# Reallocation of the eight PSUM banks: a fourth bank for the edge-sum steps, and a shared bank for the expert tiles' input transposes and results

A Trainium2 kernel in raw Bass, reviewed for correctness before it was run.

## The reference

~~~python
import numpy as np
import jax
import jax.numpy as jnp
def _softmax(x, axis=-1):
    return jax.nn.softmax(x, axis=axis)
def _gelu(x):
    return jax.nn.gelu(x, approximate=True)
def _silu(x):
    return jax.nn.silu(x)
def _sigmoid(x):
    return jax.nn.sigmoid(x)
def _layernorm(x, axis=-1, eps=1e-05):
    m = jnp.mean(x, axis=axis, keepdims=True)
    v = jnp.var(x, axis=axis, keepdims=True)
    return (x - m) / jnp.sqrt(v + eps)
def _scatter_add(tgt, idx, src, axis=0):
    return tgt.at[idx].add(src)
def _segment_sum(src, seg, n):
    return jax.ops.segment_sum(src, seg, n)
kernel_name = 'mk_gnn_ffn_d1_gnn_r8_42f988'
def setup_inputs(seed: int=0):
    np.random.seed(seed)
    _w = jnp.asarray
    def _rec_inputs():
        import jax
        import jax.numpy as jnp
        _gk = jax.random.key(seed)
        x = -0.0006008 + 1.001 * jax.random.normal(jax.random.fold_in(_gk, 1), (6250, 256), jnp.float32)
        src = jax.random.randint(jax.random.fold_in(_gk, 2), (100000,), 0, 6250, jnp.int32)
        dst = jax.random.randint(jax.random.fold_in(_gk, 3), (100000,), 0, 6250, jnp.int32)
        _o = jnp.argsort(dst, stable=True)
        src = src[_o]
        dst = dst[_o]
        return (x, src, dst)
    x, src, dst = _rec_inputs()
    def _L0_gnn_setup():
        import jax, jax.numpy as jnp
        import numpy as np
        N_NODES = 1250
        key = jax.random.key(seed)
        k1, k2, k3, k4 = jax.random.split(key, 4)
        h = jax.random.normal(k1, (N_NODES, 256), dtype=jnp.float32)
        edge_index = jax.random.randint(k2, (2, 40000), 0, N_NODES, dtype=jnp.int64)
        W = jax.random.normal(k3, (256, 512), dtype=jnp.float32) * (1.0 / np.sqrt(512.0))
        b = jax.random.normal(k4, (256,), dtype=jnp.float32) * 0.01
        return {'h': h, 'edge_index': edge_index, 'W': W, 'b': b}
    _L0_gnn_all = _L0_gnn_setup()
    _L0_gnn_in = {k: v for k, v in _L0_gnn_all.items() if k in ('W', 'b')}
    del _L0_gnn_all
    def _L0_ffn_setup():
        import jax, jax.numpy as jnp
        import numpy as np
        E = 8
        K = 2
        D = 256
        H = 512
        DOUT = 256
        EPS = 1e-05
        key = jax.random.key(seed)
        ks = jax.random.split(key, 9)
        s = 0.02
        return {'x': jax.random.normal(ks[0], (4, 1024, D), jnp.float32), 'gamma': 1.0 + 0.05 * jax.random.normal(ks[1], (D,), jnp.float32), 'beta': 0.05 * jax.random.normal(ks[2], (D,), jnp.float32), 'Wr': 0.01 * jax.random.normal(ks[3], (D, E), jnp.float32), 'br': jnp.zeros((E,), jnp.float32), 'W1': s * jax.random.normal(ks[4], (E, D, H), jnp.float32), 'b1': s * jax.random.normal(ks[5], (E, H), jnp.float32), 'W2': s * jax.random.normal(ks[6], (E, H, DOUT), jnp.float32), 'b2': s * jax.random.normal(ks[7], (E, DOUT), jnp.float32)}
    _L0_ffn_all = _L0_ffn_setup()
    _L0_ffn_in = {k: v for k, v in _L0_ffn_all.items() if k in ('gamma', 'beta', 'Wr', 'br', 'W1', 'b1', 'W2', 'b2')}
    del _L0_ffn_all
    return {'x': x, 'src': src, 'dst': dst, 'L0_gnn_W': _L0_gnn_in['W'], 'L0_gnn_b': _L0_gnn_in['b'], 'L0_ffn_gamma': _L0_ffn_in['gamma'], 'L0_ffn_beta': _L0_ffn_in['beta'], 'L0_ffn_Wr': _L0_ffn_in['Wr'], 'L0_ffn_br': _L0_ffn_in['br'], 'L0_ffn_W1': _L0_ffn_in['W1'], 'L0_ffn_b1': _L0_ffn_in['b1'], 'L0_ffn_W2': _L0_ffn_in['W2'], 'L0_ffn_b2': _L0_ffn_in['b2']}
def reference(x, src, dst, L0_gnn_W, L0_gnn_b, L0_ffn_gamma, L0_ffn_beta, L0_ffn_Wr, L0_ffn_br, L0_ffn_W1, L0_ffn_b1, L0_ffn_W2, L0_ffn_b2):
    import jax
    import jax.numpy as jnp
    def _L0_gnn_ref(h, edge_index, W, b):
        import jax, jax.numpy as jnp
        import numpy as np
        N_NODES = 1250
        src, dst = (edge_index[0], edge_index[1])
        n = h.shape[0]
        msg_sum = jax.ops.segment_sum(h[src], dst, num_segments=n)
        deg = jax.ops.segment_sum(jnp.ones_like(src, dtype=h.dtype), dst, num_segments=n)
        agg = msg_sum / jnp.maximum(deg, 1.0)[:, None]
        h_total = jnp.concatenate([h, agg], axis=1)
        return h_total @ W.T + b
    def _L0_ffn_ref(x, gamma, beta, Wr, br, W1, b1, W2, b2):
        import jax, jax.numpy as jnp
        import numpy as np
        E = 8
        K = 2
        D = 256
        H = 512
        DOUT = 256
        EPS = 1e-05
        mu = jnp.mean(x, axis=-1, keepdims=True)
        var = jnp.mean(jnp.square(x - mu), axis=-1, keepdims=True)
        xn = (x - mu) * jax.lax.rsqrt(var + EPS) * gamma + beta
        logits = jnp.einsum('bsd,de->bse', xn, Wr) + br
        top_vals, top_idx = jax.lax.top_k(logits, K)
        w = jax.nn.softmax(top_vals, axis=-1)
        w_full = jnp.einsum('bsk,bske->bse', w, jax.nn.one_hot(top_idx, E, dtype=w.dtype))
        y = jnp.zeros(x.shape[:-1] + (DOUT,), x.dtype)
        for e in range(E):
            h = jax.nn.gelu(jnp.einsum('bsd,dh->bsh', xn, W1[e]) + b1[e], approximate=False)
            y_e = jnp.einsum('bsh,hd->bsd', h, W2[e]) + b2[e]
            y = y + y_e * w_full[..., e, None]
        return y
    edge_index = jnp.stack([src, dst])
    x = x + _L0_gnn_ref(_layernorm(x, axis=-1), edge_index, L0_gnn_W, L0_gnn_b)
    x = x + _L0_ffn_ref(_layernorm(x, axis=-1)[None], L0_ffn_gamma, L0_ffn_beta, L0_ffn_Wr, L0_ffn_br, L0_ffn_W1, L0_ffn_b1, L0_ffn_W2, L0_ffn_b2)[0]
    return x
_drawn_inputs = setup_inputs
def setup_inputs(seed=0):
    import zlib
    import numpy as np
    out = dict(_drawn_inputs(seed))
    spreads = {'L0_ffn_br': (0.0, 0.1)}
    factors = {'L0_gnn_b': 7.441,
     'L0_ffn_gamma': 7.443,
     'L0_ffn_beta': 6.444,
     'L0_ffn_b1': 8.0,
     'L0_ffn_b2': 5.237}
    for name, (base, spread) in spreads.items():
        noise = np.random.default_rng([zlib.crc32(name.encode()), seed]).standard_normal(out[name].shape)
        drawn = base * np.exp(spread * noise) if base else spread * noise
        out[name] = jnp.asarray(drawn.astype(out[name].dtype))
    for name, factor in factors.items():
        out[name] = (out[name] * factor).astype(out[name].dtype)
    return out
~~~

## The kernel before

This version passed the check below.

Parts that the change does not touch are left out, as marked.

~~~python
import concourse.bass as bass
from concourse import mybir
F32 = mybir.dt.float32
BF16 = mybir.dt.bfloat16
I32 = mybir.dt.int32
U32 = mybir.dt.uint32
ALU = mybir.AluOpType
ACT = mybir.ActivationFunctionType
AX_X = mybir.AxisListType.X
ds = bass.ds
P = 128
EPS = 1e-5
class Signal:
    def __init__(self, nc, name):
        self.sem = nc.alloc_semaphore(name)
    def up(self, instruction):
        instruction.then_inc(self.sem, 1)
    def wait(self, engine, item=0):
        if item >= 0:
            engine.wait_ge(self.sem, item + 1)
class Own:
    def __init__(self, nc, name, engine):
        self.sem, self.engine, self.count = nc.alloc_semaphore(name), engine, 0
# ... lines 24 to 31 left out
def build(nc, x, src, dst, gnn_w, gnn_b, gamma, beta, wr, br, w1, b1, w2, b2, out):
    pe, dve, act, pool, sp = nc.tensor, nc.vector, nc.scalar, nc.gpsimd, nc.sync
    N, D = x.shape
    (E,) = src.shape
    X, _, H = w1.shape
    DO = w2.shape[2]
    DC, HC = D // P, H // P
    NT = -(-N // P)
    ET = -(-E // P)
    TAIL = N - (NT - 1) * P
    LB = 7
    NLB = NT // LB
    assert NT == LB * NLB and D == 256 and DO == D and H == 512 and X == 8
    SPR = 17
    STEPS = ET + NT - 1
    CELLS = SPR * NT
    assert CELLS - SPR < STEPS <= CELLS
    RING = SPR
    HALF = 9
    LINE = 20
    GB = 7
    GS = CELLS // GB
    assert GS * GB == CELLS and GS <= P
    FIRSTS = ET - 1
    TABLE = ET + 1
    FULL_ROWS, REST = E // P, E % P
    assert FULL_ROWS == ET - 1 and REST
    NOWHERE = 2 * NT * P
    WHOLE = 512 // SPR * SPR
    GW = D + 1
    BANKS = 3
    YB = 7
    AHEAD = 15
    FETCH = 6
    PACE = 7
    SIZES = [6, 6, 6, 5, 5, 5, 4, 3, 3, 2, 2, 1, 1]
    BATCHES = [(sum(SIZES[:b]), sum(SIZES[:b + 1])) for b in range(len(SIZES))]
    BM = max(hi - lo for lo, hi in BATCHES)
    NB = len(BATCHES)
    assert BATCHES[-1][1] == NT and SIZES[-1] == 1
    ROW = D + 4
    QUEUE = (NT + 2) * P
    IDLE = X * QUEUE
    TRASH = IDLE + P
    QROWS = TRASH + 2 * P
    ALL_TILES = (2 * N + X * (P - 1)) // P
    SHORT = 2 * (NT * P - N) + X * (P - 1)
    UPTO = [0] + [max(0, -(-(2 * P * hi - SHORT) // P)) for _, hi in BATCHES[:-1]] + [ALL_TILES]
    JB = max(UPTO[b + 1] - UPTO[b] for b in range(NB))
    LISTED = [sum(-(-(UPTO[a + 1] - UPTO[a]) // 4) * 4 for a in range(b)) for b in range(NB + 1)]
    QT = LISTED[NB]
    OUT_ROWS = out.shape[0]
    assert OUT_ROWS >= N + P and OUT_ROWS >= NT * P
    def sb(name, shape, dt=F32):
        return nc.alloc_sbuf_tensor(name, shape, dt)
    def sem(name):
        return nc.alloc_semaphore(name)
    h_rows = nc.dram_tensor("h_rows", (NT * P, D), F32).ap()
    x_rows = nc.dram_tensor("x_rows", (NT * P, D), F32).ap()
    comb = nc.dram_tensor("comb", (TABLE, 2 * P), I32).ap()
    queue = nc.dram_tensor("queue", (QROWS, ROW), F32).ap()
    def at(base, offset, *shape):
# ... lines 94 to 99 left out
        if len(shape) == 3:
            v = v.rearrange("p (a b c) -> p a b c", a=shape[0], b=shape[1])
        return v, offset + n
    slot_row = sb("slot_row", [1, NT, LINE], I32)
    region = sb("region", [P, X * DC * H + X * HC * DO])
    acc = sb("acc", [P, NT, GW])
    work = sb("work", [P, RING * GW + SPR * P])
    expert_buf = sb("expert_buf", [P, 2 * (ROW + D + H) + DC * H + YB * DO])
    pay = sb("pay", [P, 2, BM, ROW])
    rel = sb("rel", [P, CELLS], BF16)
    srcs = sb("srcs", [P, CELLS], I32)
    b2_bc = sb("b2_bc", [P, X, DO])
    wgt = sb("wgt", [P, 2 * DC, D])
    own = sb("own", [P, 2, D])
# ... lines 114 to 158 left out
    w1_sb, o = at(region, 0, X, DC, H)
    w2_sb, o = at(region, o, X, HC, DO)
    wflat = work[:, :]
    fst_i, o = at(wflat, 0, FIRSTS)
# ... lines 163 to 197 left out
    assert o <= 2 * BM * ROW
    grow, o = at(wflat, 0, RING, GW)
    hot, o = at(wflat, o, SPR, P)
    qrow, xt, gel, ysb = [None] * 2, [None] * 2, [None] * 2, [None] * YB
    o = 0
    for h in range(2):
        qrow[h], o = at(eflat, o, ROW)
        xt[h], o = at(eflat, o, D)
        gel[h], o = at(eflat, o, H)
    w1_now, o = at(eflat, o, DC, H)
    for h in range(YB):
        ysb[h], o = at(eflat, o, DO)
    b1_sb = gel[0][0:X, :]
    beta_at = at(gel[1], 0, DC, X * X)[0]
    psum = [nc.alloc_psum_tensor(f"psum{n}", [P, 512], F32) for n in range(8)]
    STEP_BANKS, PAIR, ROUTE, XT, HID, Y = psum[0:3], psum[3], psum[4], psum[5], psum[6], psum[7]
    s_fst, s_dst, s_src, s_pads, s_gw, s_small, s_tail = (sem(n) for n in ("s_fst", "s_dst", "s_src", "s_pads", "s_gw", "s_small", "s_tail"))
    s_x = [sem(f"s_x{b}") for b in range(NLB)]
    s_hst = [sem("s_hst0"), sem("s_hst1")]
    s_tab, s_xrows, s_w1, s_w2 = sem("s_tab"), sem("s_xrows"), sem("s_w1"), sem("s_w2")
    got = [sem(f"got{k}") for k in range(RING)]
    s_own = sem("s_own")
    s_out = [sem(f"s_out{b}") for b in range(NB)]
    s_sent = [sem(f"s_sent{b}") for b in range(NB)]
    s_pad, s_zero, s_b1 = sem("s_pad"), sem("s_zero"), sem("s_b1")
    s_row = [sem("s_row0"), sem("s_row1")]
    s_add = sem("s_add")
    iotas, pads_up, tail_up, consts_up, fst_up, diag_up, less_up, ind_up, coef_up = (
        Signal(nc, n) for n in ("iotas", "pads_up", "tail_up", "consts_up", "fst_up", "diag_up", "less_up", "ind_up", "coef_up"))
    spread, wgt_t, ranked, placed = (Signal(nc, n) for n in ("spread", "wgt_t", "ranked", "placed"))
    eidx_up, rows_up, wgt_up, step_cols = (Signal(nc, n) for n in ("eidx_up", "rows_up", "wgt_up", "step_cols"))
# ... lines 229 to 234 left out
    lt_up, lt_cp, lg_up, dif_up, ex_up, both_up, rank_up, rank_cp, place_up, total_up, list_up = (
        Signal(nc, n) for n in ("lt_up", "lt_cp", "lg_up", "dif_up", "ex_up", "both_up", "rank_up", "rank_cp", "place_up", "total_up", "list_up"))
    beta_up, br_mm, b1_mm, b1_up, b1_t, b1_cp, w1_up, wr_up, padrow_up, zeros_up = (
        Signal(nc, n) for n in ("beta_up", "br_mm", "b1_mm", "b1_up", "b1_t", "b1_cp", "w1_up", "wr_up", "padrow_up", "zeros_up"))
    qt_up, xt_up, w1c_up, hid_up, gel_up, y_up, row_up, yb_up, ys_up = (
        Signal(nc, n) for n in ("qt_up", "xt_up", "w1c_up", "hid_up", "gel_up", "y_up", "row_up", "yb_up", "ys_up"))
    d_own, a_own, g_own = Own(nc, "d_own", dve), Own(nc, "a_own", act), Own(nc, "g_own", pool)
    def ends(t):
        return [r for r in range(NT) if (r + 1) * STEPS // NT - 1 == t]
    def slot_batch(r):
        return next(b for b in range(NB) if r < BATCHES[b][1])
    GROUPS = [g for b, (lo, hi) in enumerate(BATCHES) for g in ((b, lo, hi - 1), (b, hi - 1, hi)) if g[1] < g[2]]
    def closes(t):
        return [g for g, (_, _, hi) in enumerate(GROUPS) if hi * STEPS // NT - 1 == t]
    def logits_at(t):
        return [r for _, lo, hi in GROUPS for r in range(lo, hi) if hi * STEPS // NT - 1 + 13 + 2 * (r - lo) == t]
    def size(b):
        return BATCHES[b][1] - BATCHES[b][0]
    def after(b, n):
        return BATCHES[b][1] * STEPS // NT - 1 + n
    CHOICE = [after(b, 16) for b in range(NB)]
    RANKS = [t + 2 for t in CHOICE]
    PLACES = [t + 4 for t in CHOICE]
    LISTS = [t + 7 for t in CHOICE]
    SCATTER = [t + AHEAD if t + AHEAD < STEPS else max(t + 3, STEPS) for t in PLACES]
    begin_at = []
    for b in range(NB):
        t = SCATTER[b] + 2 * size(b) + 7
        for j in range(UPTO[b], UPTO[b + 1]):
            if begin_at:
                t = max(t, begin_at[-1] + (PACE if begin_at[-1] + PACE < STEPS else 3))
            begin_at.append(t)
    SENT_AT = [t + 10 + AHEAD if t + 10 + AHEAD < STEPS else max(t + 11, STEPS) for t in begin_at]
    END = SENT_AT[-1] + 2
    def begins(t):
        return [j for j in range(ALL_TILES) if begin_at[j] == t]
    def batch_of(j):
        return next(b for b in range(NB) if j < UPTO[b + 1])
    def cell(j):
        return LISTED[batch_of(j)] + j - UPTO[batch_of(j)]
    def experts(engine, name, b):
        n = UPTO[b + 1] - UPTO[b]
        regs = [engine.alloc_register(f"{name}{b}_{i}") for i in range(n)]
        engine.load(regs, ew_i[0:1, LISTED[b]:LISTED[b] + n])
        return [engine.snap(g, donate=True, min_val=0, max_val=X - 1) for g in regs]
    def banks(j):
        return psum[0:3] if begin_at[j] >= STEPS and j % 2 else psum[5:8]
    def before(j):
        return max((i for i in range(j) if banks(i)[0] is banks(j)[0]), default=-1)
    def sync_head():
        pads_up.wait(sp)
        sp.dma_start(comb[FULL_ROWS:ET, REST:P], pad_d[0:1, REST:P]).then_inc(s_pads, 16)
        sp.dma_start(comb[FULL_ROWS:ET, P + REST:2 * P], pad_s[0:1, REST:P]).then_inc(s_pads, 16)
        sp.dma_start(comb[ET:TABLE, 0:P], pad_d[0:1, :]).then_inc(s_pads, 16)
        sp.dma_start(comb[ET:TABLE, P:2 * P], pad_s[0:1, :]).then_inc(s_pads, 16)
        for b in range(NLB):
            t0, t1 = b * LB, min((b + 1) * LB, NT - 1)
            sp.dma_start(xall[:, t0:t1, :], x[t0 * P:t1 * P, :].rearrange("(t p) d -> p t d", p=P)).then_inc(s_x[b], 16)
        tail_up.wait(sp)
        sp.dma_start(xall[0:TAIL, NT - 1, :], x[(NT - 1) * P:N, :]).then_inc(s_tail, 16)
        for b in range(NLB):
            h_up.wait(sp, b)
            sp.dma_start(h_rows[b * LB * P:(b + 1) * LB * P, :].rearrange("(t p) d -> p t d", p=P), hst[b % 2]).then_inc(s_hst[b % 2], 16)
        for b in range(NLB):
            sp.dma_start(x_rows[b * LB * P:(b + 1) * LB * P, :].rearrange("(t p) d -> p t d", p=P), xall[:, b * LB:(b + 1) * LB, :]).then_inc(s_xrows, 16)
    def sync_stream():
        rows_up.wait(sp)
        src_t.wait(sp, 1)
        sp.dma_start(b1_sb, b1).then_inc(s_b1, 16)
        zeros_up.wait(sp)
        sp.dma_start(out[NT * P:NT * P + P, :], xn_t[:, :]).then_inc(s_zero, 16)
        for t in range(-1, END):
# ... lines 307 to 310 left out
            for e in range(X):
                if t == 12 + 6 * e:
                    sp.dma_start(w1_sb[:, e, :, :], w1[e].rearrange("(c p) h -> p c h", p=P)).then_inc(s_w1, 16)
                if t == 64 + 6 * e:
                    sp.dma_start(w2_sb[:, e, :, :], w2[e].rearrange("(k p) o -> p k o", p=P)).then_inc(s_w2, 16)
            if t == 114:
                sp.dma_start(b2_bc[:, :, :], b2.unsqueeze(0).broadcast_to([P, X, DO])).then_inc(s_w2, 16)
            for r in [0] if t == -1 else [q + 1 for q in ends(t - 9) if q + 1 < NT]:
                x1_up.wait(sp, r - 1)
                row = sp.value_load(base_row[0:1, r:r + 1], min_val=0, max_val=(NT - 1) * P)
                sp.dma_start(own[:, 0, :], h_rows[ds(row, P), :]).then_inc(s_own, 16)
                sp.dma_start(own[:, 1, :], x_rows[ds(row, P), :]).then_inc(s_own, 16)
            for r in ends(t - 9):
                x1_up.wait(sp, r)
                row = sp.value_load(base_row[0:1, r:r + 1], min_val=0, max_val=(NT - 1) * P)
                b = next(b for b in range(NB) if r < BATCHES[b][1])
                sp.dma_start(out[ds(row, P), :], acc[:, r, 0:D]).then_inc(s_out[b], 16)
            if t == 40:
                padrow_up.wait(sp)
                sp.dma_start(queue[IDLE:IDLE + P, :], padrow[:, :]).then_inc(s_pad, 16)
            if t == LISTS[NB - 2] + 2:
# ... lines 332 to 334 left out
                for g in starts:
                    row = sp.snap(g, donate=True, min_val=0, max_val=IDLE - 2 * P)
                    sp.dma_start(queue[ds(row, 2 * P), :].rearrange("(a p) d -> p a d", p=P),
                                 padrow[:, :].unsqueeze(1).broadcast_to([P, 2, ROW])).then_inc(s_pad, 16)
            for j in begins(t + FETCH):
                h, b = j % 2, batch_of(j)
# ... lines 341 to 347 left out
                row = sp.value_load(off_i[0:1, cell(j):cell(j) + 1], min_val=0, max_val=IDLE)
                sp.dma_start(qrow[h], queue[ds(row, P), :]).then_inc(s_row[h], 16)
        sp.wait_ge(s_add, 16 * ALL_TILES)
        for b, (lo, hi) in enumerate(BATCHES):
            sp.wait_ge(s_out[b], 16 * (hi - lo))
    def scalar_head():
        act.dma_start(fst_i[0:1, :], dst[P:E:P].unsqueeze(0), allow_slow_non_contiguous=True).then_inc(s_fst, 16)
        full = FULL_ROWS * P
        act.dma_start(comb[0:FULL_ROWS, 0:P], dst[0:full].rearrange("(a b) -> a b", b=P)).then_inc(s_dst, 16)
# ... lines 357 to 360 left out
        act.dma_start(gb_row[:, :], gnn_b.unsqueeze(0)).then_inc(s_small, 16)
        act.dma_start(gam[:, :], gamma.rearrange("(c p) -> p c", p=P), allow_slow_non_contiguous=True).then_inc(s_small, 16)
        act.dma_start(bet[:, :], beta.rearrange("(c p) -> p c", p=P), allow_slow_non_contiguous=True).then_inc(s_small, 16)
        act.dma_start(wr_sb[:, :, :], wr.rearrange("(c p) e -> p c e", p=P)).then_inc(s_small, 16)
        act.dma_start(br_row[:, :], br.unsqueeze(0)).then_inc(s_small, 16)
        for b in range(NLB):
            ln_var.wait(act, b)
# ... lines 368 to 378 left out
    def scalar_stream():
        expert = {}
        for t in range(END):
# ... lines 382 to 384 left out
            for r in ends(t - 4):
                pair_up.wait(act, r)
                prod_up.wait(act, r - 1)
                pair_cp.up(act.copy(pair_t[:, :], PAIR[:, :]))
            if t == 105:
                b1_t.wait(act)
                b1_cp.up(act.copy(b1_col[:, :], HID[:, 0:HC * X]))
            if 106 <= t < 106 + 3 * X and t % 3 == 106 % 3:
                for c in range(DC):
                    i = act.activation(w1_sb[:, (t - 106) // 3, c, :], w1_sb[:, (t - 106) // 3, c, :], ACT.Identity, scale=gam[:, c:c + 1])
                w1_up.up(i)
            for g in closes(t - 10):
# ... lines 397 to 400 left out
            for g in closes(t - 12):
# ... lines 402 to 405 left out
                for r in range(lo, hi):
                    n = r - BATCHES[b][0]
                    xn_up.up(act.activation(pay[:, b % 2, n, 0:D], acc[:, r, 0:D], ACT.Identity, bias=nm[:, n:n + 1], scale=rr[:, n:n + 1]))
            for r in logits_at(t):
                lt_up.wait(act, r)
                lg_up.wait(act, r - 1)
                if r == 0:
                    act.wait_ge(s_zero, 16)
                lt_cp.up(act.copy(xn_t[:, :], ROUTE[:, 0:D]))
            for b in range(NB):
                if CHOICE[b] + 1 != t:
                    continue
                dif_up.wait(act, b)
                n = BATCHES[b][1] - BATCHES[b][0]
                ex_up.up(act.activation(half[:, 0:n], dif[:, 0:n], ACT.Tanh, scale=0.5))
            for j in begins(t):
                if j == 0:
                    w1_up.wait(act, X - 1)
                if j in UPTO:
                    list_up.wait(act, batch_of(j))
                    expert[batch_of(j)] = experts(act, "a", batch_of(j))
                hid_up.wait(act, j - 1)
                e = expert[batch_of(j)][j - UPTO[batch_of(j)]]
                w1c_up.up(act.copy(w1_now, w1_sb[:, ds(e, 1), :, :].rearrange("p a c h -> p (a c) h")))
                qt_up.wait(act, j)
                xt_up.up(act.copy(xt[j % 2], banks(j)[0][:, 0:D]))
            for j in begins(t - 3):
                hid_up.wait(act, j)
                y_up.wait(act, j - 2)
                e = expert[batch_of(j)][j - UPTO[batch_of(j)]]
                for k in range(HC):
                    i = act.activation(gel[j % 2][:, k * P:(k + 1) * P], banks(j)[1][:, k * P:(k + 1) * P], ACT.Gelu, bias=b1_col[:, ds(e + k * X, 1)])
                gel_up.up(i)
            for j in begins(t - 8):
                yb_up.wait(act, j)
                ys_up.up(act.activation(ysb[j % YB], ysb[j % YB], ACT.Identity, scale=wcol[:, j % YB:j % YB + 1]))
    def gpsimd_head():
        pool.iota(iota_i, [[1, CELLS]], channel_multiplier=0)
        pool.iota(pcol_i[:, :], [[0, 1]], channel_multiplier=1)
        pool.iota(step_i[:, :], [[GS, GB]], channel_multiplier=1)
        iotas.up(pool.iota(qbase_i[:, :], [[QUEUE, X]], channel_multiplier=0))
        acc_zero.up(pool.memset(acc[:, :, :], 0.0))
        eidx_up.wait(pool)
        pool.wait_ge(s_dst, 16)
        pool.wait_ge(s_src, 16)
        pool.wait_ge(s_pads, 16 * 6)
        for g in range(GB):
            pool.indirect_dma_start(tab_i[0:GS, g, :], None, comb, bass.IndirectOffsetOnAxis(e_idx[0:GS, g:g + 1], 0)).then_inc(s_tab, 16)
    def gpsimd_stream():
# ... lines 455 to 458 left out
        for t in range(END):
            if t < STEPS:
                summed.wait(pool, t - RING)
                pool.indirect_dma_start(grow[:, t % RING, 0:D], None, h_rows,
                                        bass.IndirectOffsetOnAxis(srcs[:, t:t + 1], 0)).then_inc(got[t % RING], 16)
            for b in range(NB):
                for n in range(2 * size(b)):
                    if t == SCATTER[b] + n:
# ... lines 467 to 470 left out
                        pool.indirect_dma_start(queue, bass.IndirectOffsetOnAxis(place_i[:, b % 2, n % 2, n // 2:n // 2 + 1], 0),
                                                pay[:, b % 2, n // 2, :], None).then_inc(s_sent[b], 16)
            for j in [i for i in range(ALL_TILES) if SENT_AT[i] == t]:
                b = batch_of(j)
                if j in UPTO:
# ... lines 476 to 479 left out
                if j:
                    pool.wait_ge(s_add, 16 * j)
                pool.indirect_dma_start(out, bass.IndirectOffsetOnAxis(tok_idx[:, j % YB:j % YB + 1], 0), ysb[j % YB], None,
                                        compute_op=ALU.add).then_inc(s_add, 16)
    def tensor_head():
        consts_up.wait(pe)
        fst_up.wait(pe)
        pe.matmul(psum[0][0:NT, 0:512], ones[0:1, 0:NT], fst_f[0:1, 0:512], start=True, stop=True)
        spread.up(pe.matmul(psum[1][0:NT, 0:FIRSTS - 512], ones[0:1, 0:NT], fst_f[0:1, 512:FIRSTS], start=True, stop=True))
        pe.wait_ge(s_gw, 16)
        for c in range(2 * DC):
# ... lines 491 to 494 left out
        diag_up.wait(pe)
        spread.up(pe.matmul(psum[2][0:NT, 0:NT], ones[0:NT, 0:NT], diag[0:NT, 0:NT], start=True, stop=True))
        less_up.wait(pe)
        ranked.up(pe.matmul(psum[3][0:NT, 0:2], less[0:NT, 0:NT], counts[0:NT, 0:2], start=True, stop=True))
        ind_up.wait(pe)
        for g in range(GB):
            i = pe.matmul(psum[6][0:GS, 2 * g:2 * g + 2], ind[0:NT, g * GS:(g + 1) * GS], coef[0:NT, :], start=True, stop=True)
        placed.up(i)
        pe.matmul(psum[0][0:1, 0:WHOLE], rank48[0:NT, 0:1], ind[0:NT, 0:WHOLE], start=True, stop=True)
        pe.matmul(psum[1][0:1, 0:CELLS - WHOLE], rank48[0:NT, 0:1], ind[0:NT, WHOLE:CELLS], start=True, stop=True)
        placed.up(pe.matmul(psum[7][:, 0:NT], coef[0:NT, 1:2].broadcast_to([NT, P]), order[0:NT, 0:NT], start=True, stop=True))
        wgt_up.wait(pe)
        rows_up.wait(pe)
        for g in range(GB):
            dst_f.wait(pe, g)
            i = pe.transpose(psum[4 + g // 4][:, (g % 4) * GS:(g % 4 + 1) * GS], tab_f[0:GS, g, 0:P], ident[0:GS, 0:GS])
            if g in (3, GB - 1):
                dst_t.up(i)
        for g in range(GB):
            src_f.wait(pe, g)
            i = pe.transpose(psum[6 + g // 4][:, (g % 4) * GS:(g % 4 + 1) * GS], tab_f[0:GS, g, P:2 * P], ident[0:GS, 0:GS])
            if g in (3, GB - 1):
                src_t.up(i)
    def tensor_stream():
# ... lines 519 to 522 left out
        for t in range(END):
            if t < STEPS:
                r, k = divmod(t, SPR)
                pe.wait_ge(got[t % RING], 16 * (t // RING + 1))
                if k in (0, HALF):
                    hot_up.wait(pe, 2 * r + (k == HALF))
                added.wait(pe, t - BANKS)
                summed.up(pe.matmul(STEP_BANKS[t % BANKS][:, 0:GW], hot[:, k, :], grow[:, t % RING, :], start=True, stop=True))
            for r in ends(t - 3):
                agg_up.wait(pe, r)
                pe.wait_ge(s_own, 32 * (r + 1))
                x1_up.wait(pe, r - 1)
                for c in range(DC):
                    pe.transpose(PAIR[:, c * P:(c + 1) * P], own[:, 0, c * P:(c + 1) * P], ident[:, :])
                for c in range(DC):
                    i = pe.transpose(PAIR[:, D + c * P:D + (c + 1) * P], acc[:, r, c * P:(c + 1) * P], ident[:, :])
                pair_up.up(i)
            for r in ends(t - 6):
                pair_cp.wait(pe, r)
                for c in range(2 * DC):
                    pe.matmul(PAIR[:, 0:D], pair_t[:, c * P:(c + 1) * P], wgt[:, c, :], start=(c == 0), stop=False)
                prod_up.up(pe.matmul(PAIR[:, 0:D], ones[0:1, :], gb_row[0:1, :], start=False, stop=True))
            if t == 85:
                beta_up.wait(pe)
                for c in range(DC):
                    pe.matmul(XT[:, 0:X], bet[:, c:c + 1].broadcast_to([P, P]), wr_sb[:, c, :], start=(c == 0), stop=False)
                br_mm.up(pe.matmul(XT[:, 0:X], ones[0:1, :], br_row[0:1, :], start=False, stop=True))
            if 87 <= t < 87 + X:
                e = t - 87
                pe.wait_ge(s_w1, 16 * X)
                for c in range(DC):
                    i = pe.matmul(Y[0:X, :], beta_at[:, c, e * X:(e + 1) * X], w1_sb[:, e, c, :],
                                  start=(e == 0 and c == 0), stop=(e == X - 1 and c == DC - 1))
                if e == X - 1:
                    b1_mm.up(i)
            if t == 101:
                b1_up.wait(pe)
                for k in range(HC):
                    i = pe.transpose(HID[:, k * X:(k + 1) * X], b1_sb[:, k * P:(k + 1) * P], ident[0:X, 0:X])
                b1_t.up(i)
            for r in logits_at(t):
                b = slot_batch(r)
                xn_up.wait(pe, r)
                lt_cp.wait(pe, r - 1)
                if r == BATCHES[b][0]:
                    rank_cp.wait(pe, b - 1)
                    wr_up.wait(pe)
                for c in range(DC):
                    i = pe.transpose(ROUTE[:, c * P:(c + 1) * P], pay[:, b % 2, r - BATCHES[b][0], c * P:(c + 1) * P], ident[:, :])
                lt_up.up(i)
            for r in logits_at(t - 1):
                n = r - BATCHES[slot_batch(r)][0]
                lt_cp.wait(pe, r)
                for c in range(DC):
                    i = pe.matmul(ROUTE[:, D + n * X:D + (n + 1) * X], xn_t[:, c * P:(c + 1) * P], wr_sb[:, c, :],
                                  start=(c == 0), stop=(c == DC - 1))
                lg_up.up(i)
            for b in range(NB):
                if t != RANKS[b]:
                    continue
                n = size(b)
                both_up.wait(pe, b)
                rk = ROUTE[:, 320:320 + n * X].rearrange("p (a b) -> p a b", a=n)
                pe.matmul(rk, tri_b[:, :], both[:, 0:n, :], start=True, stop=True)
                for j in range(n - 1):
                    pe.matmul(rk[:, j + 1:n, :], ones_b[:, :], both[:, j:j + 1, :].broadcast_to([P, n - 1 - j, X]),
                              start=False, stop=True, skip_group_check=True)
                rank_up.up(pe.matmul(ROUTE[:, 384:384 + n * X].rearrange("p (a b) -> p a b", a=n), ones_b[:, :], both[:, 0:n, :], start=True, stop=True))
            for j in begins(t - 3):
                w1c_up.wait(pe, j)
                xt_up.wait(pe, j)
                gel_up.wait(pe, before(j))
                for k in range(HC):
                    units = slice(k * P, (k + 1) * P)
                    for c in range(DC):
                        i = pe.matmul(banks(j)[1][:, units], w1_now[:, c, units], xt[j % 2][:, c * P:(c + 1) * P],
                                      start=(c == 0), stop=(c == DC - 1))
                hid_up.up(i)
            for j in begins(t):
                pe.wait_ge(s_row[j % 2], 16 * (j // 2 + 1))
                xt_up.wait(pe, before(j))
                if begin_at[j] >= STEPS:
                    added.wait(pe, STEPS - 1)
                if j == 0:
                    b1_cp.wait(pe)
                for c in range(DC):
                    i = pe.transpose(banks(j)[0][:, c * P:(c + 1) * P], qrow[j % 2][:, c * P:(c + 1) * P], ident[:, :])
                qt_up.up(i)
            for j in begins(t - 6):
                if j == 0:
                    pe.wait_ge(s_w2, 16 * (X + 1))
                if j in UPTO:
                    list_up.wait(pe, batch_of(j))
                    expert[batch_of(j)] = experts(pe, "p", batch_of(j))
                e = expert[batch_of(j)][j - UPTO[batch_of(j)]]
                gel_up.wait(pe, j)
                yb_up.wait(pe, before(j))
                for k in range(HC):
                    i = pe.matmul(banks(j)[2][:, 0:DO], gel[j % 2][:, k * P:(k + 1) * P],
                                  w2_sb[:, ds(e, 1), k, :].rearrange("p a o -> p (a o)"), start=(k == 0), stop=(k == HC - 1))
                y_up.up(i)
    def tile_stats(b):
        dve.wait_ge(s_x[b], 16)
        if b == NLB - 1:
            dve.wait_ge(s_tail, 16)
        for j in range(LB):
            i = dve.bn_stats(stats[:, j, :], xall[:, b * LB + j, :])
        d_own.then(i)
        for j in range(LB):
            i = dve.bn_aggr(mvh[:, b * LB + j, :], stats[:, j, :])
        d_own.then(i)
        ln_var.up(dve.tensor_scalar(sd[:, b, :], mvh[:, b * LB:(b + 1) * LB, 1], EPS, None, ALU.add))
    def tile_scales(b):
        r = rstd[:, b * LB:(b + 1) * LB]
# ... lines 637 to 639 left out
    def vector_head():
        dve.memset(pad_s, 0)
        pads_up.up(dve.memset(pad_d, NOWHERE))
        tail_up.up(dve.memset(xall[96:P, NT - 1, :], 0.0))
        dve.memset(ones[:, :], 1.0)
        dve.memset(ones_b[:, :], 1.0)
        dve.memset(counts[:, :], 1.0)
# ... lines 647 to 653 left out
        dve.tensor_scalar(tri_b[:, :], iota[:, :], pcol[:, 0:1], None, ALU.is_gt)
        i = dve.tensor_scalar(ident[:, :], iota[:, :], pcol[:, 0:1], None, ALU.is_equal)
        d_own.up(i)
        consts_up.up(dve.memset(zcol[:, :], 0.0))
# ... lines 658 to 662 left out
        for b_, below in ((0, below_lo), (1, below_hi)):
            dve.tensor_scalar(below[0:NT, 0:512], psum[0][0:NT, 0:512], bound[0:NT, b_:b_ + 1], None, ALU.is_lt)
            i = dve.tensor_scalar(below[0:NT, 512:FIRSTS], psum[1][0:NT, 0:FIRSTS - 512], bound[0:NT, b_:b_ + 1], None, ALU.is_lt)
        d_own.then(i)
        dve.tensor_reduce(lohi[0:NT, 0:1], below_lo[0:NT, :], AX_X, ALU.add)
# ... lines 668 to 670 left out
        d_own.then(dve.scalar_tensor_tensor(sort_key[0:NT, :], counts[0:NT, 0:1], 64.0, pcol[0:NT, :], ALU.mult, ALU.add))
        diag_up.up(dve.tensor_scalar(diag[0:NT, 0:NT], ident[0:NT, 0:NT], sort_key[0:NT, 0:1], None, ALU.mult))
        tile_scales(0)
        tile_stats(1)
# ... lines 675 to 803 left out
    def vector_stream():
# ... lines 805 to 818 left out
        for t in range(END):
            r, k = divmod(t, SPR)
            if t < STEPS:
                if k == 0:
                    slot_of = [dve.alloc_register(f"slot{r}_{q}") for q in range(SPR)]
                    dve.load(slot_of, slot_row[0:1, r:r + 1, 0:SPR].rearrange("p a k -> p (a k)"))
                    summed.wait(dve, t - 1)
                    one_hot(HALF, SPR - HALF, t + HALF)
                slot = dve.snap(slot_of[k], donate=True, min_val=0, max_val=NT - 1)
                sums = acc[:, ds(slot, 1), :].rearrange("p a c -> p (a c)")
                summed.wait(dve, t)
                added.wait(dve, t - 1)
                added.up(dve.tensor_tensor(sums, sums, STEP_BANKS[t % BANKS][:, 0:GW], ALU.add))
                if k == HALF - 1 and r + 1 < NT:
                    one_hot(0, HALF, (r + 1) * SPR)
            for r in ends(t):
                added.wait(dve, t)
                d_own.then(dve.tensor_scalar(rdeg[:, r:r + 1], acc[:, r, D:GW], 1.0, None, ALU.max))
                deg_up.up(dve.reciprocal(rdeg[:, r:r + 1], rdeg[:, r:r + 1]))
            for r in ends(t - 8):
                prod_up.wait(dve, r)
                dve.wait_ge(s_own, 32 * (r + 1))
                x1_up.up(dve.tensor_tensor(acc[:, r, 0:D], PAIR[:, 0:D], own[:, 1, :], ALU.add))
                x1_up.wait(dve, r)
                d_own.then(dve.bn_stats(stats[:, 0, :], acc[:, r, 0:D]))
# ... lines 844 to 849 left out
            for g in closes(t - 11):
                b, lo, hi = GROUPS[g]
                cols = slice(lo - BATCHES[b][0], hi - BATCHES[b][0])
                sd_up.wait(dve, g)
                xn_up.wait(dve, BATCHES[b][0] - 1)
                d_own.then(dve.reciprocal(rr[:, cols], sd2[:, cols]))
                rr_up.up(dve.scalar_tensor_tensor(nm[:, cols], mv[:, lo:hi, 0], -1.0, rr[:, cols], ALU.mult, ALU.mult))
            if t == 30:
                dve.wait_ge(s_small, 16 * 5)
                d_own.then(dve.memset(beta_at[:, :, :], 0.0))
                for c in range(DC):
                    i = dve.tensor_copy(beta_at[:, c, 0:X * X:X + 1], bet[:, c:c + 1].broadcast_to([P, X]))
                beta_up.up(i)
            if t == 87:
                br_mm.wait(dve)
                dve.tensor_copy(br_bc[:, :], XT[:, 0:X])
                for c in range(DC):
                    i = dve.tensor_scalar(wr_sb[:, c, :], wr_sb[:, c, :], gam[:, c:c + 1], None, ALU.mult)
                wr_up.up(i)
            if t == 97:
                b1_mm.wait(dve)
                dve.wait_ge(s_b1, 16)
                b1_up.up(dve.tensor_tensor(b1_sb, b1_sb, Y[0:X, :], ALU.add))
            for b in range(NB):
                if t == CHOICE[b]:
                    route_choice(b)
                if t == PLACES[b]:
                    route_places(b)
                if t == LISTS[b]:
                    tile_list(b)
            for j in begins(t - 1):
                h = j % 2
                dve.wait_ge(s_row[h], 16 * (j // 2 + 1))
                y = j % YB
                if j >= YB:
                    dve.wait_ge(s_add, 16 * (j - YB + 1))
                dve.tensor_copy(tok_idx[:, y:y + 1], qrow[h][:, D:D + 1])
                d_own.then(dve.tensor_scalar(wcol[:, y:y + 1], qrow[h][:, D + 1:D + 2], eq_[:, cell(j):cell(j) + 1], qrow[h][:, D + 2:D + 3], ALU.is_equal, ALU.mult))
                row_up.up(dve.tensor_scalar(wcol[:, y:y + 1], wcol[:, y:y + 1], qrow[h][:, D + 3:D + 4], None, ALU.add))
            for j in begins(t - 7):
                if j in UPTO:
                    expert[batch_of(j)] = experts(dve, "v", batch_of(j))
                e = expert[batch_of(j)][j - UPTO[batch_of(j)]]
                y_up.wait(dve, j)
                row_up.wait(dve, j)
                yb_up.up(dve.tensor_tensor(ysb[j % YB], banks(j)[2][:, 0:DO], b2_bc[:, ds(e, 1), :].rearrange("p a o -> p (a o)"), ALU.add))
    sync_head()
    scalar_head()
    gpsimd_head()
    tensor_head()
    vector_head()
    sync_stream()
    scalar_stream()
    gpsimd_stream()
    tensor_stream()
    vector_stream()
_INS = ['x', 'src', 'dst', 'L0_gnn_W', 'L0_gnn_b', 'L0_ffn_gamma', 'L0_ffn_beta', 'L0_ffn_Wr', 'L0_ffn_br',
        'L0_ffn_W1', 'L0_ffn_b1', 'L0_ffn_W2', 'L0_ffn_b2']
def kernel(**inputs):
    import numpy as _np
    import concourse.bacc as _bacc
    from concourse import mybir as _mybir
    from concourse.bass_utils import run_bass_kernel_spmd as _run
    nc = _bacc.Bacc("TRN2", target_bir_lowering=False, num_devices=1)
    arrays, args = {}, []
    for name in _INS:
        a = _np.ascontiguousarray(inputs[name])
        arrays[f"in_{name}_dram"] = a
        args.append(nc.dram_tensor(f"in_{name}_dram", a.shape, _mybir.dt.from_np(a.dtype), kind="ExternalInput").ap())
    n, d = inputs['x'].shape
    rows = (-(-n // P) + 1) * P
    args.append(nc.dram_tensor("out_dram", (rows, d), _mybir.dt.float32, kind="ExternalOutput").ap())
    build(nc, *args)
    r = _run(nc, [arrays], core_ids=[0])
    return r.results[0]["out_dram"][:n]
~~~

## The change

The edge-sum stream gets a fourth PSUM bank, so TensorE can run one more step ahead of VectorE's additions. To free that bank, an expert tile's transposed input and its output share one bank, `TURN`, as column halves while the stream runs. Each tile's output matmul moves to its own schedule `y_at`, which, within a batch, places it after the next tile's transpose. Once the steps are over, odd tiles use the released step banks 0 and 1 for transpose and hidden layer, and results go to banks 2 and 3.

~~~diff
--- before.py
+++ after.py
@@ -58,9 +58,9 @@
     assert FULL_ROWS == ET - 1 and REST
     NOWHERE = 2 * NT * P
     WHOLE = 512 // SPR * SPR
     GW = D + 1
-    BANKS = 3
+    BANKS = 4
     YB = 7
     AHEAD = 15
     FETCH = 6
     PACE = 7
@@ -209,9 +209,9 @@
         ysb[h], o = at(eflat, o, DO)
     b1_sb = gel[0][0:X, :]
     beta_at = at(gel[1], 0, DC, X * X)[0]
     psum = [nc.alloc_psum_tensor(f"psum{n}", [P, 512], F32) for n in range(8)]
-    STEP_BANKS, PAIR, ROUTE, XT, HID, Y = psum[0:3], psum[3], psum[4], psum[5], psum[6], psum[7]
+    STEP_BANKS, PAIR, ROUTE, TURN, HID = psum[0:4], psum[4], psum[5], psum[6], psum[7]
     s_fst, s_dst, s_src, s_pads, s_gw, s_small, s_tail = (sem(n) for n in ("s_fst", "s_dst", "s_src", "s_pads", "s_gw", "s_small", "s_tail"))
     s_x = [sem(f"s_x{b}") for b in range(NLB)]
     s_hst = [sem("s_hst0"), sem("s_hst1")]
     s_tab, s_xrows, s_w1, s_w2 = sem("s_tab"), sem("s_xrows"), sem("s_w1"), sem("s_w2")
@@ -263,12 +263,17 @@
         for j in range(UPTO[b], UPTO[b + 1]):
             if begin_at:
                 t = max(t, begin_at[-1] + (PACE if begin_at[-1] + PACE < STEPS else 3))
             begin_at.append(t)
-    SENT_AT = [t + 10 + AHEAD if t + 10 + AHEAD < STEPS else max(t + 11, STEPS) for t in begin_at]
+    y_at = []
+    for t in begin_at:
+        y_at.append(max(t + (9 if t < STEPS else 6), y_at[-1] + 1 if y_at else 0))
+    SENT_AT = [t + 4 + AHEAD if t + 4 + AHEAD < STEPS else max(t + 5, STEPS) for t in y_at]
     END = SENT_AT[-1] + 2
     def begins(t):
         return [j for j in range(ALL_TILES) if begin_at[j] == t]
+    def results(t):
+        return [j for j in range(ALL_TILES) if y_at[j] == t]
     def batch_of(j):
         return next(b for b in range(NB) if j < UPTO[b + 1])
     def cell(j):
         return LISTED[batch_of(j)] + j - UPTO[batch_of(j)]
@@ -276,12 +281,24 @@
         n = UPTO[b + 1] - UPTO[b]
         regs = [engine.alloc_register(f"{name}{b}_{i}") for i in range(n)]
         engine.load(regs, ew_i[0:1, LISTED[b]:LISTED[b] + n])
         return [engine.snap(g, donate=True, min_val=0, max_val=X - 1) for g in regs]
-    def banks(j):
-        return psum[0:3] if begin_at[j] >= STEPS and j % 2 else psum[5:8]
-    def before(j):
-        return max((i for i in range(j) if banks(i)[0] is banks(j)[0]), default=-1)
+    def in_tail(j):
+        return begin_at[j] >= STEPS
+    def turned(j):
+        return psum[0] if in_tail(j) and j % 2 else TURN
+    def hidden(j):
+        return psum[1] if in_tail(j) and j % 2 else HID
+    def result(j):
+        return TURN[:, D:2 * D] if not in_tail(j) else psum[2 if j % 2 else 3][:, 0:D]
+    def result_bank(j):
+        return TURN if not in_tail(j) else psum[2 if j % 2 else 3]
+    def turned_before(bank, n):
+        return max((i for i in range(n) if turned(i) is bank), default=-1)
+    def hidden_before(j):
+        return max((i for i in range(j) if hidden(i) is hidden(j)), default=-1)
+    def result_before(bank, t):
+        return max((i for i in range(ALL_TILES) if result_bank(i) is bank and y_at[i] < t), default=-1)
     def sync_head():
         pads_up.wait(sp)
         sp.dma_start(comb[FULL_ROWS:ET, REST:P], pad_d[0:1, REST:P]).then_inc(s_pads, 16)
         sp.dma_start(comb[FULL_ROWS:ET, P + REST:2 * P], pad_s[0:1, REST:P]).then_inc(s_pads, 16)
@@ -427,17 +444,17 @@
                 hid_up.wait(act, j - 1)
                 e = expert[batch_of(j)][j - UPTO[batch_of(j)]]
                 w1c_up.up(act.copy(w1_now, w1_sb[:, ds(e, 1), :, :].rearrange("p a c h -> p (a c) h")))
                 qt_up.wait(act, j)
-                xt_up.up(act.copy(xt[j % 2], banks(j)[0][:, 0:D]))
+                xt_up.up(act.copy(xt[j % 2], turned(j)[:, 0:D]))
             for j in begins(t - 3):
                 hid_up.wait(act, j)
                 y_up.wait(act, j - 2)
                 e = expert[batch_of(j)][j - UPTO[batch_of(j)]]
                 for k in range(HC):
-                    i = act.activation(gel[j % 2][:, k * P:(k + 1) * P], banks(j)[1][:, k * P:(k + 1) * P], ACT.Gelu, bias=b1_col[:, ds(e + k * X, 1)])
+                    i = act.activation(gel[j % 2][:, k * P:(k + 1) * P], hidden(j)[:, k * P:(k + 1) * P], ACT.Gelu, bias=b1_col[:, ds(e + k * X, 1)])
                 gel_up.up(i)
-            for j in begins(t - 8):
+            for j in results(t - 2):
                 yb_up.wait(act, j)
                 ys_up.up(act.activation(ysb[j % YB], ysb[j % YB], ACT.Identity, scale=wcol[:, j % YB:j % YB + 1]))
     def gpsimd_head():
         pool.iota(iota_i, [[1, CELLS]], channel_multiplier=0)
@@ -544,15 +561,15 @@
                 prod_up.up(pe.matmul(PAIR[:, 0:D], ones[0:1, :], gb_row[0:1, :], start=False, stop=True))
             if t == 85:
                 beta_up.wait(pe)
                 for c in range(DC):
-                    pe.matmul(XT[:, 0:X], bet[:, c:c + 1].broadcast_to([P, P]), wr_sb[:, c, :], start=(c == 0), stop=False)
-                br_mm.up(pe.matmul(XT[:, 0:X], ones[0:1, :], br_row[0:1, :], start=False, stop=True))
+                    pe.matmul(TURN[:, 0:X], bet[:, c:c + 1].broadcast_to([P, P]), wr_sb[:, c, :], start=(c == 0), stop=False)
+                br_mm.up(pe.matmul(TURN[:, 0:X], ones[0:1, :], br_row[0:1, :], start=False, stop=True))
             if 87 <= t < 87 + X:
                 e = t - 87
                 pe.wait_ge(s_w1, 16 * X)
                 for c in range(DC):
-                    i = pe.matmul(Y[0:X, :], beta_at[:, c, e * X:(e + 1) * X], w1_sb[:, e, c, :],
+                    i = pe.matmul(HID[0:X, :], beta_at[:, c, e * X:(e + 1) * X], w1_sb[:, e, c, :],
                                   start=(e == 0 and c == 0), stop=(e == X - 1 and c == DC - 1))
                 if e == X - 1:
                     b1_mm.up(i)
             if t == 101:
@@ -590,36 +607,38 @@
                 rank_up.up(pe.matmul(ROUTE[:, 384:384 + n * X].rearrange("p (a b) -> p a b", a=n), ones_b[:, :], both[:, 0:n, :], start=True, stop=True))
             for j in begins(t - 3):
                 w1c_up.wait(pe, j)
                 xt_up.wait(pe, j)
-                gel_up.wait(pe, before(j))
+                gel_up.wait(pe, hidden_before(j))
                 for k in range(HC):
                     units = slice(k * P, (k + 1) * P)
                     for c in range(DC):
-                        i = pe.matmul(banks(j)[1][:, units], w1_now[:, c, units], xt[j % 2][:, c * P:(c + 1) * P],
+                        i = pe.matmul(hidden(j)[:, units], w1_now[:, c, units], xt[j % 2][:, c * P:(c + 1) * P],
                                       start=(c == 0), stop=(c == DC - 1))
                 hid_up.up(i)
             for j in begins(t):
                 pe.wait_ge(s_row[j % 2], 16 * (j // 2 + 1))
-                xt_up.wait(pe, before(j))
+                xt_up.wait(pe, turned_before(turned(j), j))
+                yb_up.wait(pe, result_before(turned(j), t))
                 if begin_at[j] >= STEPS:
                     added.wait(pe, STEPS - 1)
                 if j == 0:
                     b1_cp.wait(pe)
                 for c in range(DC):
-                    i = pe.transpose(banks(j)[0][:, c * P:(c + 1) * P], qrow[j % 2][:, c * P:(c + 1) * P], ident[:, :])
+                    i = pe.transpose(turned(j)[:, c * P:(c + 1) * P], qrow[j % 2][:, c * P:(c + 1) * P], ident[:, :])
                 qt_up.up(i)
-            for j in begins(t - 6):
+            for j in results(t):
                 if j == 0:
                     pe.wait_ge(s_w2, 16 * (X + 1))
                 if j in UPTO:
                     list_up.wait(pe, batch_of(j))
                     expert[batch_of(j)] = experts(pe, "p", batch_of(j))
                 e = expert[batch_of(j)][j - UPTO[batch_of(j)]]
                 gel_up.wait(pe, j)
-                yb_up.wait(pe, before(j))
+                yb_up.wait(pe, result_before(result_bank(j), t))
+                xt_up.wait(pe, turned_before(result_bank(j), sum(1 for b in begin_at if b <= t)))
                 for k in range(HC):
-                    i = pe.matmul(banks(j)[2][:, 0:DO], gel[j % 2][:, k * P:(k + 1) * P],
+                    i = pe.matmul(result(j), gel[j % 2][:, k * P:(k + 1) * P],
                                   w2_sb[:, ds(e, 1), k, :].rearrange("p a o -> p (a o)"), start=(k == 0), stop=(k == HC - 1))
                 y_up.up(i)
     def tile_stats(b):
         dve.wait_ge(s_x[b], 16)
@@ -861,16 +880,16 @@
                     i = dve.tensor_copy(beta_at[:, c, 0:X * X:X + 1], bet[:, c:c + 1].broadcast_to([P, X]))
                 beta_up.up(i)
             if t == 87:
                 br_mm.wait(dve)
-                dve.tensor_copy(br_bc[:, :], XT[:, 0:X])
+                dve.tensor_copy(br_bc[:, :], TURN[:, 0:X])
                 for c in range(DC):
                     i = dve.tensor_scalar(wr_sb[:, c, :], wr_sb[:, c, :], gam[:, c:c + 1], None, ALU.mult)
                 wr_up.up(i)
             if t == 97:
                 b1_mm.wait(dve)
                 dve.wait_ge(s_b1, 16)
-                b1_up.up(dve.tensor_tensor(b1_sb, b1_sb, Y[0:X, :], ALU.add))
+                b1_up.up(dve.tensor_tensor(b1_sb, b1_sb, HID[0:X, :], ALU.add))
             for b in range(NB):
                 if t == CHOICE[b]:
                     route_choice(b)
                 if t == PLACES[b]:
@@ -885,15 +904,15 @@
                     dve.wait_ge(s_add, 16 * (j - YB + 1))
                 dve.tensor_copy(tok_idx[:, y:y + 1], qrow[h][:, D:D + 1])
                 d_own.then(dve.tensor_scalar(wcol[:, y:y + 1], qrow[h][:, D + 1:D + 2], eq_[:, cell(j):cell(j) + 1], qrow[h][:, D + 2:D + 3], ALU.is_equal, ALU.mult))
                 row_up.up(dve.tensor_scalar(wcol[:, y:y + 1], wcol[:, y:y + 1], qrow[h][:, D + 3:D + 4], None, ALU.add))
-            for j in begins(t - 7):
+            for j in results(t - 1):
                 if j in UPTO:
                     expert[batch_of(j)] = experts(dve, "v", batch_of(j))
                 e = expert[batch_of(j)][j - UPTO[batch_of(j)]]
                 y_up.wait(dve, j)
                 row_up.wait(dve, j)
-                yb_up.up(dve.tensor_tensor(ysb[j % YB], banks(j)[2][:, 0:DO], b2_bc[:, ds(e, 1), :].rearrange("p a o -> p (a o)"), ALU.add))
+                yb_up.up(dve.tensor_tensor(ysb[j % YB], result(j), b2_bc[:, ds(e, 1), :].rearrange("p a o -> p (a o)"), ALU.add))
     sync_head()
     scalar_head()
     gpsimd_head()
     tensor_head()
~~~

## The check

The check is the build for the chip, then a run in the instruction-level simulator with its race detector on. The run must end, and the outputs must be finite and agree with the reference within bounds. The ways it can end:

A. it passes
B. a data race: two accesses to the same memory (SBUF, PSUM or DRAM) that nothing orders, a PSUM bank conflict among them
C. a semaphore race: a wait that different increments can meet, or an increment or clear that is not ordered with a wait and can change what the wait sees
D. deadlock or hang: instructions wait on each other for ever, whether the build finds the cycle, the simulator stops, or the run times out
E. NaN or inf turns up in an output or on the way
F. wrong values: finite, but they differ from the reference by more than the check allows
G. a read of memory that was never written or still holds another tile's data, or an access out of bounds
H. the build refuses the kernel: no space, an operand or instruction that the hardware rules do not allow, or a check of the builder such as low-precision accumulation
I. the chip stops the program with an error

## The review, before the run

**Sizes.** N=6250 gives NT=49, ET=782, STEPS=830 and ALL_TILES=105. `UPTO` is 0, 4, 16, 28, 38, 48, 58, 66, 72, 78, 82, 86, 88, 105. Near the end of the stream `begin_at` is j77:812, j78:819, j79:826, j80:829, j81:832, j82:841. `y_at` is 821, 828, 835, 838, 839, 847. Tile 80 begins three steps after tile 79 but still counts as a stream tile.

**TURN (psum[6]), the least trusted place.** PE writes both halves, ACT reads the left and DVE reads the right. The Trainium skill's PSUM page makes the collision unit a bank and quadrant, so disjoint columns are not enough.
- A transpose waits `xt_up.wait(pe, turned_before(turned(j), j))` and `yb_up.wait(pe, result_before(turned(j), t))`.
- A result waits `yb_up` of the previous result in its bank, and `xt_up` of the last tile transposed into that bank among those begun at or before t.
- When both fall in one step, PE emits the transpose first. `y_at[i] < t` and `b <= t` match that order.

Transition, worked out on PE:
- 826: transpose 79 waits result 77's read.
- 828: result 78 waits xt 79.
- 829: transpose 80 waits yb 78.
- 835: result 79 waits xt 80 and yb 78.
- 838: result 80 waits yb 79.
- 841: transpose 82 waits xt 80 and yb 80.

Every access to the bank is in one chain.

**Deadlock.** The tightest edge is PE at 829 waiting for DVE's `results(828)` in DVE iteration 829. That iteration needs only step matmul 829, issued at the top of PE iteration 829, and result 78, issued at 828.
- Result waits on `xt_up` point at ACT iterations no later than t. Those need hidden j-1 and transpose j, both emitted before `results(t)`.
- ACT's `y_up.wait(act, j - 2)` for j=81 falls at 835, and PE's result 79 at 835 does not need that gelu.

**Tail banks.** `added.wait(pe, STEPS - 1)` precedes tile 81's transpose, so all DVE reads of psum[0:4] are over before PE reuses them. Tile 81 uses banks 0, 1 and 2; tile 82 uses TURN, HID and psum[3]. Hidden reuse waits `gel_up` of the same bank's previous tile (82 waits 80, 83 waits 81). Result reuse waits `yb_up` the same way.

**Step banks.** PE waits `added(t - 4)` before rewriting `t % 4`. Hot and gather reuse depend on `summed` and `hot_up`, not on `BANKS`.

**Banks that moved against the head.**
- psum[3] held only the rank result in the shown head. `ind_up` depends on that result, so its read is over long before step 3.
- PAIR is now psum[4], first written at t=18. Its destination columns feed the one-hots needed at step 0. This reader is in omitted code, so a small doubt remains.
- TURN at 85 and HID at 87 follow the source-column reads that the gathers need.

**Bias setup.** The `HID[0:X, :]` group stays open from 87 to 94 with no other HID writer. DVE reads it at 97, PE's transposes at 101 wait `b1_up`, and tile 0 waits `b1_cp`. `br_bc` is read from TURN at 87, before `wr_up`.

**Written bits.** Each result group is four consecutive PE matmuls. A transpose's start cannot fall inside it, so no partial sum loses its bits.

**Counts and buffers.**
- `y_at` strictly increases, so `y_up`, `yb_up` and `ys_up` count in tile order. DVE and ACT follow at y+1 and y+2.
- `gel[j % 2]` is held until `y_up(j)`.
- `ysb`, `wcol` and `tok_idx` have seven slots guarded by `s_add`. Up to tile 72, stream sends are at begin+28 against reuse at begin+49 or later. In the tail, tile 89 waits at DVE 865 for tile 82's send at 852.
- `SENT_AT` never decreases (j75:826, j76 and j77:830, j78:833). Pool still has 17 steps between ACT's scaling and the wait. END=922 covers the last send at 920.
- PE and DVE use expert registers only in the result loops, so their lifetimes do not overlap further.

**Shapes and numerics.** `TURN[:, D:2 * D]` is columns 256–511, inside one bank. Arithmetic and order of sums are unchanged.

Chances: A 0.88, B 0.05, C 0.01, D 0.03, E 0.005, F 0.01, G 0.005, H 0.01, I 0.

Forecast: A

## The result

The version passed the check. It also gave the right result on a Trainium2 chip.

## An earlier try

An earlier version of this change failed with a data race:

~~~text
PsumBankConflict: PSUM bank conflict (core 0): DVE READ(psum5) and the earlier Activation READ(psum5) both use PSUM bank 5, partitions 0-31, and nothing orders them: the earlier instruction is Activation instruction #91 and engine DVE is only synchronized with Activation instructions through #86. Two engines may not access one 2048-byte PSUM bank within the same 32-partition quadrant at the same time, reads included and whether or not their bytes overlap (here partitions 0-127 on Activation and 0-7 on DVE): the bank is one single-ported RAM per partition and the hardware does not arbitrate. On trn2 the NEFF runs to completion and NRT reports TRAINIUM_NC_ERROR_TYPE_PSUM_COLLISION (NRT_EXEC_COMPLETED_WITH_ERR, code 1004), a colliding read can return corrupted data and a colliding Activation or DVE write is mostly dropped; measured for every pairing of a PE write, an Activation read or write and a DVE read or write in one block, clean across quadrants and across banks. Order the two with a semaphore wait, or put them on different banks. (neuron-cc's scheduler fences such pairs, in a pass concourse does not run; Tile serializes the accesses to each PSUM bank.)
[cut]
~~~

From that version to this one:

~~~diff
--- before.py
+++ after.py
@@ -562,19 +562,19 @@
             if t == 85:
                 beta_up.wait(pe)
                 for c in range(DC):
                     pe.matmul(TURN[:, 0:X], bet[:, c:c + 1].broadcast_to([P, P]), wr_sb[:, c, :], start=(c == 0), stop=False)
                 br_mm.up(pe.matmul(TURN[:, 0:X], ones[0:1, :], br_row[0:1, :], start=False, stop=True))
             if 87 <= t < 87 + X:
                 e = t - 87
                 pe.wait_ge(s_w1, 16 * X)
                 for c in range(DC):
-                    i = pe.matmul(ROUTE[0:X, :], beta_at[:, c, e * X:(e + 1) * X], w1_sb[:, e, c, :],
+                    i = pe.matmul(HID[0:X, :], beta_at[:, c, e * X:(e + 1) * X], w1_sb[:, e, c, :],
                                   start=(e == 0 and c == 0), stop=(e == X - 1 and c == DC - 1))
                 if e == X - 1:
                     b1_mm.up(i)
             if t == 101:
                 b1_up.wait(pe)
                 for k in range(HC):
                     i = pe.transpose(HID[:, k * X:(k + 1) * X], b1_sb[:, k * P:(k + 1) * P], ident[0:X, 0:X])
                 b1_t.up(i)
             for r in logits_at(t):
@@ -882,19 +882,19 @@
             if t == 87:
                 br_mm.wait(dve)
                 dve.tensor_copy(br_bc[:, :], TURN[:, 0:X])
                 for c in range(DC):
                     i = dve.tensor_scalar(wr_sb[:, c, :], wr_sb[:, c, :], gam[:, c:c + 1], None, ALU.mult)
                 wr_up.up(i)
             if t == 97:
                 b1_mm.wait(dve)
                 dve.wait_ge(s_b1, 16)
-                b1_up.up(dve.tensor_tensor(b1_sb, b1_sb, ROUTE[0:X, :], ALU.add))
+                b1_up.up(dve.tensor_tensor(b1_sb, b1_sb, HID[0:X, :], ALU.add))
             for b in range(NB):
                 if t == CHOICE[b]:
                     route_choice(b)
                 if t == PLACES[b]:
                     route_places(b)
                 if t == LISTS[b]:
                     tile_list(b)
             for j in begins(t - 1):
                 h = j % 2
~~~

## Why

The rearrangement puts more users on some PSUM banks, so the question is whether every bank keeps one order among PE, ACT and DVE. The Trainium skill's PSUM page makes bank and quadrant the unit, reads included. The earlier try shows how little it takes to lose that order.

**The bias group, decided by the earlier try.** That version accumulated the bias in `ROUTE[0:X, :]` (psum[5]); this one uses `HID[0:X, :]` (psum[7]). PE closes the group at t = 94 and DVE reads it at t = 97.

In between, ROUTE has another user. GROUPS starts with slots 0 to 4, so `logits_at` gives r = 0 at 5*830//49 - 1 + 13 = 96. There PE transposes `pay` into ROUTE and ACT runs `lt_cp.up(act.copy(xn_t[:, :], ROUTE[:, 0:D]))`.

The tool reported a DVE read of psum5 on partitions 0-7 against an ACT read on 0-127. That shape fits these two instructions, although the message gives only a number for the ACT one and no source line for either. DVE's `b1_mm.wait(dve)` orders it only after PE's bias matmuls. It says nothing about ACT's copy.

PE's transposes at 96 had no `b1_up` wait either, so they could overwrite the first 256 columns of the bias sum before DVE read it. The message shown does not report that pair, and no comparison of values is shown.

In HID every step is chained:
- Bias matmuls run at 87 to 94, and DVE's read waits `b1_mm`.
- The transposes at 101 wait `b1_up.wait(pe)`.
- ACT's copy at 105 waits `b1_t`.
- Tile 0 begins at t = 154 behind `b1_cp.wait(pe)`.

**TURN, shared by transposes and results.** While tiles of the stream begin seven steps apart, as they do within a batch until 826, `y_at` is begin + 9 and the order is transpose j+1, result j, transpose j+2.
- Result j waits `xt_up.wait(pe, turned_before(result_bank(j), ...))`, which is ACT's read of tile j+1's transpose.
- Transpose j+2 waits `yb_up.wait(pe, result_before(turned(j), t))`, which is DVE's read of result j.

ACT's and DVE's reads are thus ordered through PE. Without the first wait, PE's write could meet ACT's read. Without the second, PE's write could meet DVE's read. Neither variant was run.

**Written bits.** A transpose into TURN that carries the start flag clears the bits of the whole bank. Each result's four matmuls are adjacent in PE's program, so no transpose falls inside an open sum.

**End of the stream.** Tiles 79, 80 and 81 begin at 826, 829 and 832. Tile 80 still counts as a stream tile, and its result at 838 waits the reads of result 79 and of its own transpose. Tile 81 is the first tail tile. It waits `added.wait(pe, STEPS - 1)` before its transpose into psum[0]. Since PE runs in program order, that one wait also covers the later uses of psum[1], psum[2] and psum[3].

**Step banks.** `added.wait(pe, t - BANKS)` and `STEP_BANKS[t % BANKS]` change together. With the wait at 4 and the index still at 3, PE could rewrite a bank before DVE's addition had read it (not run). The opposite mix would only give up the extra step.

**Not settled.** No run removes any of the waits above. Some readers of psum[3] to psum[7] in the head are in lines left out, so the handover of these banks to their users in the stream cannot be fully checked from the code shown and rests on the pass. No speed is shown.

## On a chip

The version also gave the right result on a Trainium2 chip, by the stated result. The Trainium skill's PSUM page says that colliding reads can return wrong data, near the edge of the overlap even without an error, so a correct chip run samples one timing; the bank order itself rests on the waits in the code and the race detector's pass.

## The review in hindsight

The forecast was right. The decisive step in light of the earlier try is the bias check: "The `HID[0:X, :]` group stays open from 87 to 94 with no other HID writer", followed by the waits on `b1_up` and `b1_cp`. The DVE read at 97 in that chain is the one that nothing ordered against ACT's copy when the sum was in ROUTE. The walk through TURN from 826 to 841 also matches the schedule when recounted.

A gap and a misstatement remain. The review put its least trust in TURN and treated the bias setup in one short paragraph. It ruled out other HID writers but did not say whether another engine reads the bank between PE's write and DVE's read, and another engine's read is what the earlier try failed on.

The sentence "Pool still has 17 steps between ACT's scaling and the wait" holds only up to tile 75. By the same formulas tile 77 has 830 - 823 = 7 steps and tile 78 has 833 - 830 = 3. Nothing depends on it for correctness if Pool waits a semaphore, but that line is left out above.

## What to carry to other kernels

When scratch work moves to another PSUM bank, list every user of that bank from the last one before the scratch write to the first one after its last read, other engines' reads included. The earlier try collided on two reads, one of 8 partitions and one of 128. A wait on the producer does not order two readers against each other. When two uses share one bank as column halves, check that every read by either engine lies on one chain through the writer, and that no transpose or group start falls inside an open sum.
